# A change to a kernel

A Trainium2 kernel in raw Bass. Each change is traced through the code before it is run; then its result is given, and at the end why.

## The inputs

From the reference program:

~~~python
kernel_name = 'mk_prb_d1_jaxref_r8_6c5516'
~~~

The reference program's inputs, by name, type and shape:

~~~text
L0_attn_hidden_states: float32 [4, 1024, 128]
L0_attn_Wq: float32 [128, 128]
L0_attn_bq: float32 [128]
L0_attn_Wk: float32 [32, 128]
L0_attn_bk: float32 [32]
L0_attn_Wv: float32 [32, 128]
L0_attn_bv: float32 [32]
L0_attn_Wo: float32 [128, 128]
L0_attn_bo: float32 [128]
L0_ffn_w_gate: int32 [384, 128]
L0_ffn_w_up: int32 [384, 128]
L0_ffn_w_down: int32 [128, 384]
~~~

## The kernel

This version passes the check below. Parts that the changes do not touch are left out, as marked.

~~~python
import itertools
from contextlib import ExitStack
import concourse.bass as bass
from concourse import mybir
F32 = mybir.dt.float32
BF16 = mybir.dt.bfloat16
I32 = mybir.dt.int32
ALU = mybir.AluOpType
ACT = mybir.ActivationFunctionType
AX = mybir.AxisListType
B, T, D = 4, 1024, 128
H, G = 16, 4
HD = D // H
KV = H // G
HID = 384
P = 128
W = 512
NT = T // P
NTT = B * NT
NG = B * KV
PARTS = 3
# ... lines 22 to 25 left out
PAIRS = G // 2
NH = T // W
HT = NT // NH
STEPS = NH * NT
HW = W // 2
SLOTS = 2
HU = G * HT * 2
AU = NH * HU
PER = AU // STEPS
LEAD = 48
# ... lines 36 to 38 left out
SG = G * STEPS
CH = T * B // NG
CT = CH // P
FC = HID // P
VC = 32
SCALE = HD ** -0.5
DEQUANT = 1.0 / 127.0
EPS = 1e-5
C_S0, C_Q, C_S1 = 0, 2 * D, 3 * D
C_V = C_S1 + 2 * 64
C_O = C_V + 32
C_ALL = C_O + D
B_S0, B_S1, B_Q, B_V = 0, 2, 4, 5
ORDER = (0, 1, 3, 7, 6, 4, 2, 5)
ROTATED = (1, 3, 5, 7, 0, 2, 4, 6)
# ... lines 54 to 67 stand in the diff
          10: (GATE, 2), 11: (UP, 2), 13: (NEG_T, 0), 16: (CTX, 1)}
FOR_NEXT = ((GATE, 0), (UP, 0), (GATE, 1), (UP, 1), (GATE, 2), (UP, 2), (NEG_T, 0))
MIDDLE = (GATE, UP, DOWN, PROJ)
OUTS = 2 * B
def output_steps(u):
    return {9: (STAGE, u), 12: (PROJ, 2 * u), 14: (PROJ, 2 * u + 1)}
OUT_AT = {KV * (b + 1) + 1 + h: output_steps(2 * b + h) for b in range(B - 1) for h in range(2)}
# ... lines 75 to 77 left out
def step_order(g, s):
    units = [(MAX, n) for n in range(PER * s + LEAD, PER * (s + 1) + LEAD) if g < NG - 1 or n < AU]
# ... lines 80 to 83 left out
def group_order(g):
    if g < 0:
        return [(MAX, AU + LEAD + i) for i in range(PER)]
# ... lines 87 to 92 left out
def unit(a):
    h, r = divmod(a, AU // NH)
# ... lines 95 to 112 left out
def attention_swiglu(nc, x, wf, wi, biases, bo, tables, tables_last, identity, select, out):
# ... lines 114 to 117 left out
    with ExitStack() as ctx:
        def sb(name, shape, dt=F32):
            return ctx.enter_context(nc.sbuf_tensor(name, shape, dt))
        def sem(name):
            return ctx.enter_context(nc.semaphore(name))
        def sems(name, n=2):
            return [sem(f"{name}{i}") for i in range(n)]
# ... lines 125 to 127 left out
        wf_sb = sb("wf_sb", [P, C_ALL])
        wi_sb = sb("wi_sb", [P, 3 * HID], I32)
        w_ffn = sb("w_ffn", [P, 3 * HID])
# ... lines 131 to 135 left out
        xn_T = sb("xn_T", [P, B * T])
        ctx_all = sb("ctx_all", [P, NT, NG, G * HD])
        v_all = sb("v_all", [P, NT, NG, HD])
# ... lines 139 to 149 left out
        neg_max = sb("neg_max", [P, 2 * 2, PARTS, PAIRS * HT], BF16)
        neg_max_T = sb("neg_max_T", [PARTS * G * HT, P], BF16)
        th = sb("th", [P, FC, CH])
        gu = sb("gu", [P, FC, 2 * CH])
        gated = sb("gated", [P, FC, CH])
        hid = sb("hid", [P, FC, CH])
        rec = sb("rec", [P, NH, HT, G])
        stats = sb("stats", [P, NTT, 6])
        mv = sb("mv", [P, NTT, 2])
        sums = sb("sums", [P, 2, NT])
        centre = sb("centre", [P, NT])
        ve = sb("ve", [P, NTT])
        sd = sb("sd", [P, NTT])
        rc = sb("rc", [P, NTT])
        nw = sb("nw", [P, NTT])
        rstd = sb("rstd", [P, NTT])
        shift = sb("shift", [P, NTT])
        xn = sb("xn", [P, B, NT, D])
        t1, t2 = (probs[:, 0, 2 * i:2 * i + 2, :].rearrange("p a c -> p (a c)") for i in range(2))
        rot, res = (ctx_all[:, i * NT // 2:(i + 1) * NT // 2, :, :].rearrange("p t g c -> p (t g c)")[:, 0:T]
                    for i in range(2))
        part = sb("part", [P, 2, PARTS, T], BF16)
        v_T = sb("v_T", [P, T])
        raw = [sb("raw0", [P, 2, T])[:, :, :],
               xn[:, 0:2, :, :].rearrange("p n t d -> p n (t d)"),
               xn[:, 2:4, :, :].rearrange("p n t d -> p n (t d)"), sb("raw", [P, 2, T])[:, :, :]]
        ctx_T = v_T
# ... lines 177 to 183 stand in the diff
            return banks[:, 4 + (slot - LEAD - 1) % FIRST_RING, :]
        def first_slot(a):
            return a + (a > NEG_BEHIND)
# ... lines 187 to 193 stand in the diff
        w_later_in = sem("w_later_in")
        const_in = sem("const_in")
        ffn_in = sem("ffn_in")
        ones_set = sem("ones_set")
        ones_done = sem("ones_done")
        stat = sem("stat")
        sum_done = sem("sum_done")
        eps_done = sem("eps_done")
        rope_last_in = sem("rope_last_in")
        sd_done = sem("sd_done")
# ... lines 204 to 208 left out
        xnt_done = sem("xnt_done")
        proj_ps = sem("proj_ps")
        rope_mul = sem("rope_mul")
        rope_sum = sem("rope_sum")
# ... lines 213 to 219 stand in the diff
        q_dma = sems("q_dma", B)
        k_stored = sems("k_stored")
        q_stored_too = sems("q_stored_too")
        vt_ps = sem("vt_ps")
        vt_done = sem("vt_done")
        v_ps = sem("v_ps")
        v_done = sem("v_done")
        w_done = sem("w_done")
# ... lines 228 to 230 left out
        select_done = sem("select_done")
        twin_in = sems("twin_in", B)
        bo_added = sem("bo_added")
        qa_loaded = sems("qa_loaded")
        qc_loaded = sems("qc_loaded")
# ... lines 236 to 247 left out
        ffn_up = sem("ffn_up")
        gu_done = sem("gu_done")
# ... lines 250 to 266 left out
        end_T_done = sem("end_T_done")
        NEG = 4
        NEG_ROWS = PARTS * PAIRS * HT
        Q_STEPS = 7
# ... lines 271 to 277 stand in the diff
        def normalise(eng, ops, b, done, halves=1):
            for t in range(NT):
                n = b * NT + t
                last = ops.tensor_scalar(xn[:, b, t, :], y_all[:, n, :], rstd[:, n:n + 1], shift[:, n:n + 1],
                                         ALU.mult, ALU.add)
                if (t + 1) % (NT // halves) == 0:
                    last.then_inc(done, 1)
        HALF = [slice(h * W, (h + 1) * W) for h in range(2)]
        END = [slice(i * HW, (i + 1) * HW) for i in range(2)]
        END_T = HT // 2
        @block.sync
        def _(sp):
            def load_x(b, tiles):
                sp.dma_start(y_all[:, b * NT + tiles.start:b * NT + tiles.stop, :],
                             x[b].rearrange("(t p) d -> p t d", p=P)[:, tiles, :]).then_inc(x_in[b], 16)
            load_x(0, slice(0, NT))
            load_x(1, slice(0, HT))
            for b in range(2, B):
                load_x(b, slice(0, NT))
            sp.dma_start(wf_sb[:, C_Q:C_ALL], wf[:, C_Q:C_ALL]).then_inc(w_later_in, 16)
            sp.dma_start(rope_last[:, :, :], tables_last).then_inc(rope_last_in, 16)
            def load_k(g, k_buf, loaded):
                for e in range(2):
# ... lines 301 to 304 left out
                    sp.dma_start(k_buf[e * E_ROWS:e * E_ROWS + MAX_ROW, :], rows).then_inc(loaded, 16)
            def load_q(g, q_buf, loaded):
                for e in range(2):
# ... lines 308 to 312 left out
                    rows = slice(e * E_ROWS, e * E_ROWS + MAX_ROW)
                    if q_buf in qa:
                        sp.dma_start(q_buf[rows, :, :], heads).then_inc(loaded, 16)
                    else:
                        for h in range(NH):
                            sp.dma_start(q_buf[rows, h, :, :], heads[:, :, h * W:(h + 1) * W]).then_inc(loaded, 16)
# ... lines 319 to 321 left out
            def load_neg(g, h, par):
                sp.wait_ge(neg_T_done, NH * g + h + 1)
                for e in range(2):
                    rows = qc[par][e * E_ROWS + MAX_ROW:e * E_ROWS + SCORE_ROW, h, :, :]
                    sp.dma_start(rows.rearrange("n a c -> n (a c)"),
                                 neg_max_T[e * NEG_ROWS:(e + 1) * NEG_ROWS, :]).then_inc(neg_loaded, 16)
            def store_first(n):
                for i, (in_k, in_q) in enumerate(BLOCKS):
                    if in_k == n:
                        sp.dma_start(k_rows[i, :, :], part[:, 0, n, :]).then_inc(k_stored[0], 16)
                    if in_q == n:
                        sp.dma_start(q_rows[0, i, :, :], part[:, 0, n, :]).then_inc(q_stored_too[0], 16)
            def store_last(n):
                for i, (in_k, in_q) in enumerate(BLOCKS):
                    if in_k == n:
                        sp.dma_start(k_later[:, i, :, :],
                                     part[G * HD:P, 1, n, :]).then_inc(k_stored[1], 16)
                    if in_q == n:
# ... lines 340 to 346 stand in the diff
            sp.wait_ge(select_done, 2 * (1 + PAIRS))
            for e in range(2):
                rows = slice(e * E_ROWS, e * E_ROWS + MAX_ROW)
                sp.dma_start(kc[0][rows, :], ka[0][rows, :]).then_inc(qc_loaded[0], 16)
                for h in range(NH):
# ... lines 352 to 359 stand in the diff
            sp.wait_ge(q_stored_too[0], BLOCK_DMAS)
            load_parts(1, qa[1], ka[1], qa_loaded[1])
            load_neg(0, 0, 0)
            for b in range(1, B):
                load_twins(b)
            def group(g, par, left):
                if left > 1:
                    sp.wait_ge(pv_done, STEPS * g + SLOTS)
                    load_parts(g + 1, qc[1 - par], kc[1 - par], qc_loaded[1 - par])
                load_neg(g, 1, par)
                if g == 0:
                    sp.wait_ge(q_step, Q_STEPS)
                    for n in range(PARTS):
                        store_last(n)
                if g == 1:
                    sp.wait_ge(k_stored[1], BLOCK_DMAS)
                    sp.wait_ge(q_stored_too[1], BLOCK_DMAS)
                if left > 2:
                    sp.wait_ge(a_ready, AU * (g + 1))
                    if (g + 2) % KV == 0:
                        sp.wait_ge(q_dma[(g + 2) // KV], BLOCK_DMAS)
# ... lines 381 to 385 left out
            for u in range(2 * OUTS):
                sp.wait_ge(o_done, u + 1)
                sp.dma_start(out[u // 4, (u % 4) * HW:(u % 4 + 1) * HW, :].rearrange("(t p) d -> p t d", p=P),
                             y_all[:, u * HT // 2:(u + 1) * HT // 2, :]).then_inc(out_stored, 16)
            sp.wait_ge(out_stored, 16 * 2 * OUTS)
        @block.gpsimd
        def _(pool):
            for i in range(2):
                for e in range(2):
                    nc.gpsimd.memset(kc[i][e * E_ROWS + 32:(e + 1) * E_ROWS, :], 1.0).then_inc(ones_set, 1)
            pool.wait_ge(ones_set, 4)
            pool.sem_inc(hid_done, FC)
# ... lines 398 to 407 stand in the diff
            for b in range(2, B):
                normalise(pool, nc.gpsimd, b, xn_done_pool)
# ... lines 410 to 416 stand in the diff
                    pool.wait_ge(twin_in[i], TWIN_DMAS)
                table = rope if i else rope_last
                nc.gpsimd.tensor_tensor(rows, rows, table[:, 0, :], ALU.mult).then_inc(q_step, 1)
                nc.gpsimd.tensor_tensor(twin, twin, table[:, 1, :], ALU.mult).then_inc(q_step, 1)
                pool.wait_ge(q_step, n + 2)
            def high_later(i):
                slot, n = (i + 1) % 2, Q_STEPS * i
                rows, twin = (raw[i][:, k, :] for k in range(2))
                nc.gpsimd.tensor_tensor(rows, rows, twin, ALU.add).then_inc(q_step, 1)
                if i in (1, 2):
                    pool.wait_ge(k_stored[i - 1], BLOCK_DMAS)
                    pool.wait_ge(q_stored_too[i - 1], BLOCK_DMAS)
                    pool.wait_ge(select_ps, 2 * (1 + PAIRS))
# ... lines 430 to 432 left out
                nc.gpsimd.tensor_copy(part[:, slot, 0, :], rows).then_inc(q_step, 1)
                pool.wait_ge(q_step, n + 4)
            def low_later(i):
                slot, n = (i + 1) % 2, Q_STEPS * i
                rows, twin = (raw[i][:, k, :] for k in range(2))
                nc.gpsimd.tensor_tensor(twin, rows, part[:, slot, 0, :], ALU.subtract).then_inc(q_step, 1)
                pool.wait_ge(q_step, n + 5)
                nc.gpsimd.tensor_copy(part[:, slot, 1, :], twin).then_inc(q_step, 1)
                pool.wait_ge(q_step, n + 6)
                nc.gpsimd.tensor_tensor(part[:, slot, 2, :], twin, part[:, slot, 1, :],
                                        ALU.subtract).then_inc(q_step, 1)
# ... lines 444 to 496 left out
            def store_later(b):
                for i, (_, n) in enumerate(BLOCKS):
                    pool.dma_start(q_rows[b, i, :, :], part[:, (b + 1) % 2, n, :]).then_inc(q_dma[b], 16)
# ... lines 500 to 524 left out
        def _(act):
            act.dma_start(ident[:, :], identity).then_inc(ident_in, 16)
            act.dma_start(wf_sb[:, 0:C_Q], wf[:, 0:C_Q]).then_inc(w_in, 16)
            act.dma_start(y_all[:, NT + HT:2 * NT, :],
                          x[1].rearrange("(t p) d -> p t d", p=P)[:, HT:NT, :]).then_inc(x_in[1], 16)
            act.dma_start(bias_sb[:, :], biases).then_inc(const_in, 16)
            act.dma_start(rope[:, :, :], tables).then_inc(const_in, 16)
            act.dma_start(select_sb[:, :], select.bitcast(BF16)).then_inc(select_in, 16)
            act.dma_start(wi_sb[:, :], wi).then_inc(ffn_in, 16)
            act.dma_start(bo_sb[:, :], bo.partition_broadcast(P)).then_inc(bo_in, 16)
            act.sem_inc(exp_done, G)
            def root(tiles, n):
                act.wait_ge(stat, n)
                nc.scalar.activation(sd[:, tiles], ve[:, tiles], ACT.Sqrt).then_inc(sd_done, 1)
# ... lines 539 to 545 stand in the diff
                nc.scalar.activation(part[:, 0, 0, HALF[h]], rot[:, HALF[h]], ACT.Copy).then_inc(part_hi, 1)
            def split_mid(h):
                act.wait_ge(part_res, h + 1)
                nc.scalar.activation(part[:, 0, 1, HALF[h]], res[:, HALF[h]], ACT.Copy).then_inc(part_mid, 1)
# ... lines 550 to 557 stand in the diff
                nc.scalar.activation(rows, select_bank(i), ACT.Copy).then_inc(select_done, 1)
            def copy_neg(g, h, ps):
                act.wait_ge(neg_T_ps, NH * g + h + 1)
                nc.scalar.activation(neg_max_T[:, :], ps.bitcast(BF16)[0:PARTS * G * HT, 0:P],
                                     ACT.Copy, scale=-1.0).then_inc(neg_T_done, 1)
            def copy_ctx_T(u, ps):
# ... lines 564 to 566 left out
                nc.scalar.activation(ctx_T[:, (u % 2) * W:(u % 2 + 1) * W], ps, ACT.Copy).then_inc(ctx_T_done, 1)
            def exps(g, s, heads):
                for j in heads:
                    if j == 0:
                        act.wait_ge(pv_done, STEPS * g + s + 1)
# ... lines 572 to 629 stand in the diff
            def group(g, left):
                slot = ring_slots(g)
                for s in range(1, STEPS + (left > 1)):
                    after = (g + (s + 1) // STEPS, (s + 1) % STEPS)
# ... lines 634 to 638 left out
                    for kind, n in todo:
                        if kind == GATE:
                            act.wait_ge(hid_done, FC * (g + 1) + n + 1)
                            act.wait_ge(ffn_up, 2 * (FC * (g + 1) + n) + 1)
                            nc.scalar.activation(th[:, n, :], bank(slot)[:, 0:CH], ACT.Tanh,
                                                 scale=0.5).then_inc(gu_done, 1)
                            nc.scalar.activation(gu[:, n, 0:CH], bank(slot)[:, 0:CH], ACT.Copy).then_inc(gu_done, 1)
                        if kind == UP:
                            act.wait_ge(ffn_up, 2 * (FC * (g + 1) + n) + 2)
                            nc.scalar.activation(gu[:, n, CH:2 * CH], bank(slot)[:, 0:CH],
                                                 ACT.Copy).then_inc(gu_done, 1)
# ... lines 650 to 654 left out
                    if more:
                        exps(*after, range(n_ahead, G))
                    if s % NT == NT - 1:
                        act.wait_ge(pv_done, STEPS * g + s + 1 + SLOTS)
                        if more:
                            nc.scalar.activation(acc_sb[:, s // NT, :], acc_ps[:, :], ACT.Copy).then_inc(acc_copied, 1)
                        else:
                            for i in range(2):
                                nc.scalar.activation(acc_sb[:, s // NT, END[i]], acc_ps[:, END[i]],
                                                     ACT.Copy).then_inc(end_copied, 1)
                if left == 1:
                    act.wait_ge(o_ps, 2 * (OUTS - 2))
                    for i in range(2):
                        act.wait_ge(end_T_ps, i + 1)
                        nc.scalar.activation(ctx_T[:, W + i * HW:W + (i + 1) * HW], bank(slot + 2 + i)[:, 0:HW],
                                             ACT.Copy).then_inc(end_T_done, 1)
            exps(0, 1, range(G))
# ... lines 672 to 674 left out
        def _(dve):
            dve.sem_inc(normed, 1)
            dve.sem_inc(acc_copied, 1)
            for i in range(2):
                nc.vector.memset(v_grp[i][:, :, :], 0.0)
            nc.vector.memset(neg_max[:, :, :, :], 0.0)
            nc.vector.memset(nought[:, :], 0.0)
# ... lines 682 to 698 stand in the diff
                nc.vector.reciprocal(rc[:, tiles], sd[:, tiles]).then_inc(newton, 1)
                dve.wait_ge(newton, n + 1)
                nc.vector.tensor_tensor(nw[:, tiles], ve[:, tiles], rc[:, tiles], ALU.mult).then_inc(newton, 1)
                dve.wait_ge(newton, n + 2)
                nc.vector.tensor_tensor(nw[:, tiles], nw[:, tiles], rc[:, tiles], ALU.mult).then_inc(newton, 1)
                dve.wait_ge(newton, n + 3)
                nc.vector.tensor_scalar(nw[:, tiles], nw[:, tiles], -0.5, 1.5, ALU.mult, ALU.add).then_inc(newton, 1)
                dve.wait_ge(newton, n + 4)
                nc.vector.tensor_tensor(rstd[:, tiles], nw[:, tiles], rc[:, tiles], ALU.mult).then_inc(newton, 1)
                dve.wait_ge(newton, n + 5)
                nc.vector.scalar_tensor_tensor(shift[:, tiles], mv[:, tiles, 0], -1.0, rstd[:, tiles], ALU.mult,
                                               ALU.mult).then_inc(rstd_done, 1)
            def rotate(h, n):
                dve.wait_ge(proj_ps, 2 * h + n + 1)
# ... lines 713 to 726 stand in the diff
                nc.vector.tensor_tensor(rot[:, HALF[h]], t1[:, HALF[h]], t2[:, HALF[h]], ALU.add)\
                    .then_inc(rope_sum, 1)
            def rest_of_high(h):
                dve.wait_ge(rope_sum, h + 1)
# ... lines 731 to 755 stand in the diff
                col = (j % 2 * PAIRS + j // 2) * HT + t
                nc.vector.tensor_reduce(out=mx[:, h, col, k:k + 1], in_=ps, op=ALU.max,
                                        axis=AX.X).then_inc(max_done, 1)
            def max_rows(g, h):
                dve.wait_ge(max_done, HU * (NH * g + h + 1))
                nc.vector.tensor_tensor(row_max[:, h, :], mx[:, h, :, 0], mx[:, h, :, 1],
                                        ALU.max).then_inc(row_done, 1)
            def maximum(g, a, ps):
                reduce_max(g, a, ps)
                if (a + 1) % HU == 0:
                    half = (a + 1) // HU - 1
                    dve.wait_ge(neg_step, NEG * (NH * g + half - 1))
                    max_rows(g + half // NH, half % NH)
            for a in range(LEAD):
                if a == 1:
                    root(slice(2 * NT, NTT), 2)
                reduce_max(0, a, first_bank(first_slot(a)))
                if a == HU - 1:
                    max_rows(0, 0)
            def add_ffn(g, t, ps):
                dve.wait_ge(bo_added, g // KV + 1)
                dve.wait_ge(ffn_down, CT * (g + 1) + t + 1)
                chunk = y_all[:, CT * g + t, :]
                nc.vector.tensor_tensor(chunk, chunk, ps[:, 0:D], ALU.add).then_inc(y_done, 1)
            def normalise_context(g, h, ps):
                ps = ps.rearrange("p (t j c) -> p t j c", t=HT, j=G)
# ... lines 782 to 784 left out
                nc.vector.tensor_tensor(context_half(g, h), ps[:, :, :, 0:HD],
                                        rec[:, h, :, :].unsqueeze(3).to_broadcast([P, HT, G, HD]),
                                        ALU.mult).then_inc(normed, 1)
            def normalise_end(i, ps):
                ps = ps[:, 0:HW].rearrange("p (t j c) -> p t j c", t=END_T, j=G)
                tiles = slice(i * END_T, (i + 1) * END_T)
                dve.wait_ge(end_ps, i + 1)
                nc.vector.reciprocal(rec[:, NH - 1, tiles, :], ps[:, :, :, HD]).then_inc(end_rec, 1)
# ... lines 793 to 796 left out
            def add_attention(u, ps):
                dve.wait_ge(o_ps, u + 1)
                piece = y_all[:, u * HT // 2:(u + 1) * HT // 2, :]
                nc.vector.tensor_tensor(piece, piece, ps[:, 0:HW].rearrange("p (t d) -> p t d", d=D),
                                        ALU.add).then_inc(o_done, 1)
# ... lines 802 to 817 left out
            for i in range(PER):
                maximum(0, LEAD + i, bank(i - PER))
# ... lines 820 to 822 left out
        def _(pe):
            pe.sem_inc(pv_done, SLOTS)
            pe.sem_inc(ffn_down, CT)
            def keep_busy(n):
                for _ in range(n):
                    nc.tensor.matmul(acc_ps[:, 0:P], ident[:, :], ident[:, :], start=True, stop=True)
            pe.wait_ge(ident_in, 16)
            keep_busy(IDLE_X)
            pe.wait_ge(w_in, 16)
            def transpose_xn(b, h):
                if b == 0:
                    pe.wait_ge(xn_done, h + 1)
                else:
# ... lines 836 to 849 stand in the diff
                    last = nc.tensor.matmul(s_ps[32 * b:32 * b + 32, n, h, :], wf_sb[:, c:c + 32],
                                            xn_T[:, b * T + h * W:b * T + (h + 1) * W], start=True, stop=True)
                return last
            for h in range(2):
                transpose_xn(0, h)
            for h in range(2):
                pe.wait_ge(xnt_done, h + 1)
                for n in range(2):
                    project(C_S0, 0, n, h).then_inc(proj_ps, 1)
            def replicate(h, n):
                if n == 0:
                    pe.wait_ge(part_hi, h + 1)
# ... lines 862 to 882 stand in the diff
                rows = slice(j % 2 * E_ROWS, j % 2 * E_ROWS + MAX_ROW)
                nc.tensor.matmul(ps, qa[par][rows, j // 2, t * P:(t + 1) * P],
                                 ka[par][rows, k * W:(k + 1) * W], start=True, stop=True).then_inc(a_ready, 1)
# ... lines 886 to 890 left out
            def scores(g, par, s, j):
                kt, h = s % NT, s // NT
                u = G * s + j
                if kt == 0 and j == 0:
                    pe.wait_ge(neg_loaded, (NH * g + h + 1) * 2 * 16)
                if score_before(g, u) is None:
                    pe.wait_ge(max_done, AU * g + AU - 1 + u - TAIL_U - 1)
                else:
                    pe.wait_ge(exp_done, SG * g + score_before(g, u) + 1 + G)
# ... lines 900 to 908 stand in the diff
                if a == HU:
                    pe.wait_ge(select_done, 2 * (1 + PAIRS))
                if a >= FIRST_RING:
                    pe.wait_ge(max_done, a + 1 - FIRST_RING + (NEG_BEHIND < a <= NEG_BEHIND + FIRST_RING))
                if a == NEG_BEHIND + FIRST_RING:
                    pe.wait_ge(neg_T_done, 1)
# ... lines 915 to 973 stand in the diff
                    pe.wait_ge(v_grp_done, g + 1)
                if kt == 0:
                    pe.wait_ge(acc_copied, NH * g + h + 1)
                pe.wait_ge(exp_done, SG * g + G * (s + 1) + G)
                for j in range(G):
                    last = nc.tensor.matmul(acc_ps[VC * j:VC * (j + 1), :], v_grp[par][:, kt, :],
                                            probs[:, s % SLOTS, j, :], start=(kt == 0), stop=(kt == NT - 1))
                last.then_inc(pv_done, 1)
            def ffn_down_proj(g, t, ps):
                pe.wait_ge(hid_done, FC * (g + 2))
                for c in range(FC):
                    last = nc.tensor.matmul(ps[:, 0:D], hid[:, c, t * P:(t + 1) * P],
                                            w_ffn[:, 2 * HID + c * D:2 * HID + (c + 1) * D],
                                            start=(c == 0), stop=(c == FC - 1))
                last.then_inc(ffn_down, 1)
            def transpose_context(g, h, ps):
                pe.wait_ge(acc_copied, NH * g + h + 2)
                for t in range(HT):
                    last = nc.tensor.transpose(ps[:, t * P:(t + 1) * P], acc_sb[:, h, t * P:(t + 1) * P],
                                               ident[:, :])
                last.then_inc(ctx_ps, 1)
            def transpose_stage(u, ps):
                b, h = u // 2, u % 2
                pe.wait_ge(normed, NH * (KV * b + KV - 1) + h + 2)
                for t in range(HT):
                    last = nc.tensor.transpose(ps[:, t * P:(t + 1) * P],
                                               ctx_all[:, h * HT + t, b * KV:(b + 1) * KV, :]
                                               .rearrange("p g c -> p (g c)"), ident[:, :])
                last.then_inc(ctx_T_ps, 1)
            def transpose_end(i, ps):
                pe.wait_ge(end_copied, i + 1)
                for t in range(END_T):
                    c = i * HW + t * P
                    last = nc.tensor.transpose(ps[:, t * P:(t + 1) * P], acc_sb[:, NH - 1, c:c + P], ident[:, :])
                last.then_inc(end_ps, 1)
            def stage_end(i, ps):
                pe.wait_ge(end_normed, i + 1)
                for t in range(END_T):
                    last = nc.tensor.transpose(ps[:, t * P:(t + 1) * P],
# ... lines 1013 to 1015 left out
            def project_out(u, ps):
# ... lines 1017 to 1020 left out
                for t in range(HT // 2):
                    c = u % 4 * HW + t * P
                    last = nc.tensor.matmul(ps[:, t * D:(t + 1) * D], ctx_T[:, c:c + P], wf_sb[:, C_O:C_O + D],
# ... lines 1024 to 1046 left out
            def take(g, par, slot, order, before):
                last = slot_before(g, slot)
# ... lines 1049 to 1082 left out
            def group(g, pair, par, left):
                order, before = group_order(g), group_order(g - 1)
# ... lines 1085 to 1118 left out
def kernel(**inputs):
# ... lines 1120 to 1131 left out
    def sets(q, k):
        first, last = np.concatenate([q[:FIRST_Q * HD], k]), q[FIRST_Q * HD:]
# ... lines 1134 to 1139 left out
    tiles = [np.concatenate([q] + [k] * (B - 1)) for q, k in (last[0:2], last[2:4])]
# ... lines 1141 to 1170 left out
~~~

## The check

Each version is built for the chip and then run in the instruction-level simulator with its race detector on. The run must end, and the outputs must be finite and agree with the reference within bounds. A version can fail by a data race, a semaphore race, a deadlock, NaN or inf, wrong values, a read of memory that it has not written, or a refusal by the build. The simulator fills memory that was never written with NaN and refuses most reads of bytes that still belong to an earlier tile. The race detector takes semaphore waits and drains, with what follows from them, as order. Queue order serves between TensorE's matmuls and transposes, except in the row-tile case below; on another engine it does not order a compute instruction's write after an earlier compute instruction's read, whatever the distance. It also counts as data races, when nothing orders them, two engines on one PSUM bank and 32-partition quadrant, reads included; two matmuls from different row tiles of one tiling mode into one bank and quadrant; and two Pool instructions in which different Q7 cores both read or both write the same 16 partitions, the cores being counted from each operand's start partition. A wait on an engine's compute instruction covers its earlier compute instructions. Most reads of SBUF or PSUM bytes last written under another tensor's name are refused, padding included.

## Change 1, to the kernel above

~~~diff
--- before.py
+++ after.py
@@ -54,14 +54,12 @@
 TWINS = (((0, 5), (1, 6)), ((5, 6), (0, 1)), ((6, 7), (7, 8)), ((7, 8), (6, 7)))
 assert all(ORDER[r] == ROTATED[ORDER[w]] for ws, rs in TWINS for w, r in zip(range(*ws), range(*rs)))
 FIRST_Q = H - G
-PROJECTED = (0, 1, 2, 3)
 LATER_IN = {0: 1, 2: 2, 4: 3}
 BIAS_IN = {1: 2, 3: 3}
-assert len(PROJECTED) == B
-PE_XN, PE_FFN, PE_S1, PE_V = (2, 4, 10, 12, 14, 16), (5, 7, 9), (18, 20, 22, 24), (26, 28)
-PE_VT, PE_Q = (33, 35), (30, 32, 37, 39, 41, 43)
-IDLE_X, IDLE_PARTS = 20, (3, 3, 0, 4, 2, 4)
-NEG_BEHIND = HU + 4
+PE_XN, PE_FFN, PE_Q1, PE_V = (2, 4, 12, 14, 16, 18), 6, (8, 10), (20, 22)
+PE_S1, PE_VT, PE_Q = (24, 26, 28, 30), (32, 34), (36, 38, 40, 42)
+IDLE_X, IDLE_PARTS = 20, (3, 3, 0)
+NEG_BEHIND = HU + 5
 MAX, GATE, UP, DOWN, NEG_T, CTX, STAGE, PROJ = "max", "gate", "up", "down", "neg_T", "ctx", "stage", "proj"
 CTX_END, STAGE_END = "ctx_end", "stage_end"
 JOB_AT = {1: (DOWN, 0), 2: (DOWN, 1), 3: (GATE, 0), 4: (UP, 0), 5: (NEG_T, 1), 6: (GATE, 1), 7: (UP, 1), 8: (CTX, 0),
@@ -177,7 +175,8 @@
         acc_ps = ctx.enter_context(nc.psum_tensor("acc_ps", [P, W], F32))
         banks = ctx.enter_context(nc.psum_tensor("banks", [P, S_BANKS + RING, W], F32))
         s_ps = banks[:, 0:4, :].rearrange("p (n h) w -> p n h w", n=2)
-        xnt_banks = (banks[:, 0, :], acc_ps[:, :])
+        def xnt_bank(b, h):
+            return banks[:, 2 + h, :] if b == 1 else (banks[:, 0, :], acc_ps[:, :])[h]
         def bank(slot):
             return banks[:, ring_bank(slot), :]
         def first_bank(slot):
@@ -187,7 +186,7 @@
         def select_bank(i):
             return banks[:, (6, 4, 5, 1, 2, 3)[i], :]
         def first_ffn_bank(c):
-            return banks[:, (2, 3, 1)[c], :]
+            return (banks[:, 0, :], acc_ps[:, :], banks[:, 1, :])[c]
         x_in = sems("x_in", B)
         ident_in = sem("ident_in")
         w_in = sem("w_in")
@@ -213,7 +212,7 @@
         part_hi = sem("part_hi")
         part_res = sem("part_res")
         part_mid = sem("part_mid")
-        part_lo = sems("part_lo")
+        part_lo = sem("part_lo")
         q_ps = sem("q_ps")
         raw_done = sem("raw_done")
         q_step = sem("q_step")
@@ -271,7 +270,10 @@
         DMAS = 16 * 2 * 2
         DMAS_C = 16 * 2 * (NH + 1)
         BLOCK_DMAS = 16 * len(BLOCKS)
+        X_DMAS = (16, 32, 16, 16)
+        SUMS = 2 * HT + 2
         TWIN_DMAS = 16 * len(TWINS)
+        RAW_Q, RAW_LAST = {1: 1, 2: 4, 3: 5}, (2, 3)
         block = ctx.enter_context(nc.Block())
         def context_half(g, h):
             return ctx_all[:, h * HT:(h + 1) * HT, g, :].rearrange("p t (j d) -> p t j d", j=G)
@@ -340,7 +342,7 @@
                         sp.dma_start(q_last[:, i, :, :],
                                      part[0:G * HD, 1, n, :]).then_inc(q_stored_too[1], 16)
             def load_twins(b):
-                sp.wait_ge(raw_done, 2 + b)
+                sp.wait_ge(raw_done, RAW_Q[b])
                 for (w0, w1), (r0, r1) in TWINS:
                     sp.dma_start(raw[b][w0 * H:w1 * H, 1, :], raw[b][r0 * H:r1 * H, 0, :]).then_inc(twin_in[b], 16)
             sp.wait_ge(ones_set, 4)
@@ -352,8 +354,7 @@
                     sp.dma_start(qc[0][rows, h, :, :], qa[0][rows, :, h * W:(h + 1) * W]).then_inc(qc_loaded[0], 16)
             sp.wait_ge(part_hi, 2)
             sp.wait_ge(part_mid, 2)
-            for h in range(2):
-                sp.wait_ge(part_lo[h], 1)
+            sp.wait_ge(part_lo, 2)
             for n in range(PARTS):
                 store_first(n)
             sp.wait_ge(k_stored[0], BLOCK_DMAS)
@@ -398,10 +399,6 @@
             pool.wait_ge(ffn_in, 16)
             for n, scale in ((slice(0, 2 * HID), DEQUANT), (slice(2 * HID, 3 * HID), 0.5 * DEQUANT)):
                 nc.gpsimd.tensor_scalar(w_ffn[:, n], wi_sb[:, n], scale, None, ALU.mult).then_inc(w_done, 1)
-            pool.wait_ge(part_res, 1)
-            pool.wait_ge(part_mid, 1)
-            nc.gpsimd.tensor_tensor(part[:, 0, 2, HALF[0]], res[:, HALF[0]], part[:, 0, 1, HALF[0]],
-                                    ALU.subtract).then_inc(part_lo[0], 1)
             pool.wait_ge(rstd_done, 2)
             normalise(pool, nc.gpsimd, 1, xn_done_pool)
             pool.wait_ge(rstd_done, 3)
@@ -410,7 +407,7 @@
             def rotate_later(i):
                 n = Q_STEPS * i
                 rows, twin = (raw[i][:, k, :] for k in range(2))
-                pool.wait_ge(raw_done, 2 + i)
+                pool.wait_ge(raw_done, RAW_Q[i] if i else RAW_LAST[1])
                 if i == 0:
                     pool.wait_ge(rope_last_in, 16)
                 else:
@@ -539,7 +536,7 @@
             def copy_xn_T(b):
                 for h in range(2):
                     act.wait_ge(xnt_ps, 2 * b + h + 1)
-                    nc.scalar.activation(xn_T[:, b * T + h * W:b * T + (h + 1) * W], xnt_banks[h],
+                    nc.scalar.activation(xn_T[:, b * T + h * W:b * T + (h + 1) * W], xnt_bank(b, h),
                                          ACT.Copy).then_inc(xnt_done, 1)
             def split_high(h):
                 act.wait_ge(rope_sum, h + 1)
@@ -550,8 +547,9 @@
             def copy_later(i, n):
                 k = 0 if i else n
                 col = B_Q if i else B_S1 + n
-                act.wait_ge(q_ps, 2 + i if i else n + 1)
-                nc.scalar.activation(raw[i][:, k, :], s_ps[:, n, :, :].rearrange("p a c -> p (a c)"), ACT.Identity,
+                made = RAW_Q[i] if i else RAW_LAST[n]
+                act.wait_ge(q_ps, made)
+                nc.scalar.activation(raw[i][:, k, :], s_ps[:, made % 2 if made > 1 else 1, :, :].rearrange("p a c -> p (a c)"), ACT.Identity,
                                      bias=bias_sb[:, col:col + 1]).then_inc(raw_done, 1)
             def copy_rows(i, rows):
                 act.wait_ge(select_ps, i + 1)
@@ -572,58 +570,65 @@
                     act.wait_ge(scores_ready, SG * g + G * s + j + 1)
                     nc.scalar.activation(probs[:, s % SLOTS, j, :], banks[:, score_bank(g, G * s + j), :], ACT.Exp,
                                          scale=SCALE).then_inc(exp_done, 1)
-            def root_later(tiles, made, n):
-                act.wait_ge(made, n)
-                nc.scalar.activation(sd[:, tiles], ve[:, tiles], ACT.Sqrt).then_inc(sd_done, 1)
+            def root_later(tiles, n, i):
+                act.wait_ge(eps_done, i)
+                root(tiles, n)
             def sum_tiles(b):
-                act.wait_ge(x_in[b], 32)
-                for t in range(NT):
+                k, n = (b - 1) * HT, (b - 1) * SUMS
+                act.wait_ge(x_in[b], X_DMAS[b])
+                for t in range(HT):
                     nc.scalar.activation(xn[:, b, t, :], y_all[:, b * NT + t, :], ACT.Identity,
-                                         accum_out=sums[:, 0, t:t + 1]).then_inc(sum_done, 1)
-                act.wait_ge(sum_done, NT)
-                nc.scalar.activation(centre[:, :], sums[:, 0, :], ACT.Copy, scale=-1.0 / D).then_inc(sum_done, 1)
-                nc.scalar.activation(mv[:, b * NT:(b + 1) * NT, 0], sums[:, 0, :], ACT.Copy,
+                                         accum_out=sums[:, 0, k + t:k + t + 1]).then_inc(sum_done, 1)
+                act.wait_ge(sum_done, n + HT)
+                nc.scalar.activation(centre[:, k:k + HT], sums[:, 0, k:k + HT], ACT.Copy,
+                                     scale=-1.0 / D).then_inc(sum_done, 1)
+                nc.scalar.activation(mv[:, b * NT:b * NT + HT, 0], sums[:, 0, k:k + HT], ACT.Copy,
                                      scale=1.0 / D).then_inc(sum_done, 1)
-            def sum_squares(b):
-                act.wait_ge(sum_done, NT + 2)
-                for t in range(NT):
+            def sum_squares(b, tiles):
+                k = (b - 1) * HT
+                act.wait_ge(sum_done, (b - 1) * SUMS + HT + 2)
+                for t in tiles:
                     nc.scalar.activation(xn[:, b, t, :], y_all[:, b * NT + t, :], ACT.Square,
-                                         bias=centre[:, t:t + 1], accum_out=sums[:, 1, t:t + 1]).then_inc(sum_done, 1)
+                                         bias=centre[:, k + t:k + t + 1],
+                                         accum_out=sums[:, 1, k + t:k + t + 1]).then_inc(sum_done, 1)
             root(slice(0, NT), 2 * NT + 1)
             sum_tiles(1)
+            sum_squares(1, range(HT))
             copy_xn_T(0)
-            sum_squares(1)
+            root_later(slice(NT, 2 * NT), 3 * NT + 2, 1)
+            sum_tiles(2)
             split_high(0)
+            sum_squares(2, range(HT // 2))
             split_mid(0)
-            root_later(slice(NT, 2 * NT), eps_done, 1)
+            sum_squares(2, range(HT // 2, HT))
+            split_high(1)
             copy_rows(0, ka[0][:, HALF[0]])
-            split_high(1)
             copy_rows(1, qa[0][:, 0, HALF[0]])
             split_mid(1)
             copy_rows(2, qa[0][:, 1, HALF[0]])
             copy_rows(3, ka[0][:, HALF[1]])
             for i in range(PAIRS):
                 copy_rows(4 + i, qa[0][:, i, HALF[1]])
-            root(slice(2 * NT, NTT), 6 * NT + 2)
+            root_later(slice(2 * NT, NTT), 6 * NT + 3, 2)
             copy_xn_T(1)
             nc.scalar.preload_act_table(ACT.Exp)
             for c in range(FC):
                 act.wait_ge(ffn_up, 2 * (c + 1))
                 nc.scalar.activation(th[:, c, :], first_ffn_bank(c)[:, 0:CH], ACT.Tanh, scale=0.5).then_inc(gu_done, 1)
                 nc.scalar.activation(gu[:, c, :], first_ffn_bank(c), ACT.Copy).then_inc(gu_done, 2)
+            act.wait_ge(const_in, 32)
+            copy_later(1, 0)
             for b in range(2, B):
                 copy_xn_T(b)
-            act.wait_ge(const_in, 32)
-            for n in range(2):
-                copy_later(0, n)
             act.wait_ge(vt_ps, 1)
             nc.scalar.activation(v_T[:, :], s_ps[:, 0, :, :], ACT.Identity,
                                  bias=bias_sb[:, B_V:B_V + 1]).then_inc(vt_done, 1)
-            copy_later(1, 1)
+            for n in range(2):
+                copy_later(0, n)
             act.wait_ge(v_ps, 1)
-            nc.scalar.activation(v_all[:, :, :, :], s_ps[:, 0, :, :], ACT.Copy).then_inc(v_done, 1)
+            nc.scalar.activation(v_all[:, :, :, :], s_ps[:, 1, :, :], ACT.Copy).then_inc(v_done, 1)
             copy_neg(0, 0, first_bank(NEG_BEHIND + 1))
-            copy_later(2, 1)
+            copy_later(2, 0)
             copy_later(3, 0)
             act.wait_ge(rope_sum, 2)
             exps(0, 0, range(G))
@@ -682,17 +687,23 @@
             dve.drain()
             for i in range(2):
                 nc.vector.memset(v_grp[i][:, :, HD:HD + 1], 1.0).then_inc(ones_done, 1)
-            def token_stats(b):
-                dve.wait_ge(x_in[b], 16)
-                for n in range(b * NT, (b + 1) * NT):
+            def token_stats(tiles):
+                b = tiles.start // NT
+                dve.wait_ge(x_in[b], X_DMAS[b])
+                for n in tiles:
                     nc.vector.bn_stats(stats[:, n, :], y_all[:, n, :]).then_inc(stat, 1)
-            def aggregate(b, before):
-                dve.wait_ge(stat, before + NT)
-                for n in range(b * NT, (b + 1) * NT):
+            def aggregate(tiles, before):
+                dve.wait_ge(stat, before)
+                for n in tiles:
                     nc.vector.bn_aggr(mv[:, n, :], stats[:, n, :]).then_inc(stat, 1)
             def add_eps(tiles, before):
                 dve.wait_ge(stat, before)
                 nc.vector.tensor_scalar(ve[:, tiles], mv[:, tiles, 1], EPS, None, ALU.add).then_inc(stat, 1)
+            def add_eps_sums(b):
+                k = (b - 1) * HT
+                dve.wait_ge(sum_done, b * SUMS)
+                nc.vector.tensor_scalar(ve[:, b * NT:b * NT + HT], sums[:, 1, k:k + HT], 1.0 / D, EPS, ALU.mult,
+                                        ALU.add).then_inc(eps_done, 1)
             def root(tiles, i):
                 n = 5 * i
                 dve.wait_ge(sd_done, i + 1)
@@ -713,14 +724,16 @@
                 nc.vector.scalar_tensor_tensor((t1, t2)[n][:, HALF[h]], s_ps[:, n, h, :],
                                                bias_sb[:, B_S0 + n:B_S0 + n + 1], rope[:, n, HALF[h]], ALU.add,
                                                ALU.mult).then_inc(rope_mul, 1)
-            token_stats(0)
-            aggregate(0, 0)
+            token_stats(range(NT))
+            aggregate(range(NT), NT)
             add_eps(slice(0, NT), 2 * NT)
             root(slice(0, NT), 0)
             dve.wait_ge(rstd_done, 1)
             normalise(dve, nc.vector, 0, xn_done, halves=2)
-            token_stats(2)
-            aggregate(2, 2 * NT + 1)
+            token_stats(range(NT + HT, 2 * NT))
+            aggregate(range(NT + HT, 2 * NT), 2 * NT + 1 + HT)
+            add_eps_sums(1)
+            add_eps(slice(NT + HT, 2 * NT), 3 * NT + 1)
             dve.wait_ge(const_in, 32)
             def rope_half(h):
                 dve.wait_ge(rope_mul, 2 * (h + 1))
@@ -731,25 +744,28 @@
                 dve.wait_ge(part_hi, h + 1)
                 nc.vector.tensor_tensor(res[:, HALF[h]], rot[:, HALF[h]], part[:, 0, 0, HALF[h]],
                                         ALU.subtract).then_inc(part_res, 1)
+            def low(h):
+                dve.wait_ge(part_res, h + 1)
+                dve.wait_ge(part_mid, h + 1)
+                nc.vector.tensor_tensor(part[:, 0, 2, HALF[h]], res[:, HALF[h]], part[:, 0, 1, HALF[h]],
+                                        ALU.subtract).then_inc(part_lo, 1)
             rotate(0, 0)
             rotate(0, 1)
             rope_half(0)
             rotate(1, 0)
             rest_of_high(0)
             rotate(1, 1)
-            dve.wait_ge(sum_done, 2 * NT + 2)
-            nc.vector.tensor_scalar(ve[:, NT:2 * NT], sums[:, 1, :], 1.0 / D, EPS, ALU.mult, ALU.add)\
-                .then_inc(eps_done, 1)
+            low(0)
             rope_half(1)
             root(slice(NT, 2 * NT), 1)
             rest_of_high(1)
-            token_stats(3)
-            dve.wait_ge(part_res, 2)
-            dve.wait_ge(part_mid, 2)
-            nc.vector.tensor_tensor(part[:, 0, 2, HALF[1]], res[:, HALF[1]], part[:, 0, 1, HALF[1]],
-                                    ALU.subtract).then_inc(part_lo[1], 1)
-            aggregate(3, 4 * NT + 1)
-            add_eps(slice(2 * NT, NTT), 6 * NT + 1)
+            token_stats(range(2 * NT + HT, 3 * NT))
+            low(1)
+            aggregate(range(2 * NT + HT, 3 * NT), 3 * NT + 2 + HT)
+            token_stats(range(3 * NT, NTT))
+            aggregate(range(3 * NT, NTT), 5 * NT + 2)
+            add_eps_sums(2)
+            add_eps(slice(2 * NT + HT, NTT), 6 * NT + 2)
             def reduce_max(g, a, ps):
                 dve.wait_ge(a_ready, AU * g + a + 1)
                 h, j, t, k = unit(a % AU)
@@ -836,14 +852,21 @@
                     pe.wait_ge(xn_done_pool, b)
                 if b == 1 and h == 0:
                     pe.wait_ge(rope_mul, 1)
+                if b == 1:
+                    pe.wait_ge(select_done, 2 * (1 + PAIRS))
+                if b == 2:
+                    pe.wait_ge(gu_done, 3 * (h + 1))
                 if b >= 1:
                     pe.wait_ge(xnt_done, 2 * b + h - 1)
                 for t in range(HT):
-                    last = nc.tensor.transpose(xnt_banks[h][:, t * P:(t + 1) * P], xn[:, b, h * HT + t, :],
+                    last = nc.tensor.transpose(xnt_bank(b, h)[:, t * P:(t + 1) * P], xn[:, b, h * HT + t, :],
                                                ident[:, :])
                 last.then_inc(xnt_ps, 1)
             def project(c, b, n, h):
                 return nc.tensor.matmul(s_ps[:, n, h, :], wf_sb[:, c + n * D:c + (n + 1) * D],
+                                        xn_T[:, b * T + h * W:b * T + (h + 1) * W], start=True, stop=True)
+            def project_q(b, n, h):
+                return nc.tensor.matmul(s_ps[:, n, h, :], wf_sb[:, C_Q:C_Q + D],
                                         xn_T[:, b * T + h * W:b * T + (h + 1) * W], start=True, stop=True)
             def project_tiles(n, h, columns):
                 for b, c in enumerate(columns):
@@ -862,21 +885,33 @@
                 elif n == 1:
                     pe.wait_ge(part_mid, h + 1)
                 else:
-                    pe.wait_ge(part_lo[h], 1)
+                    pe.wait_ge(part_lo, h + 1)
                 for i in range(1 + PAIRS):
                     c = (PARTS * i + n) * P
                     last = nc.tensor.matmul(select_bank((1 + PAIRS) * h + i), select_sb[:, c:c + P],
                                             part[:, 0, n, HALF[h]], start=(n == 0), stop=(n == PARTS - 1))
                     if n == PARTS - 1:
                         last.then_inc(select_ps, 1)
+            def ffn_in(chunk, n, c, ps):
+                nc.tensor.matmul(ps, w_ffn[:, n * HID + c * P:n * HID + (c + 1) * P],
+                                 xn_T[:, chunk * CH:(chunk + 1) * CH], start=True, stop=True).then_inc(ffn_up, 1)
+            def first_ffn(c):
+                for n in range(2):
+                    ffn_in(0, n, c, first_ffn_bank(c)[:, n * CH:(n + 1) * CH])
             pe.wait_ge(xnt_done, 2)
             pe.wait_ge(select_in, 16)
             for h in range(2):
                 if h == 1:
                     pe.wait_ge(rope_mul, 2 * NH)
                 for n in range(PARTS):
-                    keep_busy(IDLE_PARTS[PARTS * h + n])
+                    if h == 0:
+                        keep_busy(IDLE_PARTS[n])
                     replicate(h, n)
+                    if h == 0 and n == PARTS - 1:
+                        pe.wait_ge(w_done, 1)
+                        first_ffn(0)
+                    if h == 1 and n == 0:
+                        first_ffn(1)
             def max_unit(par, a, ps):
                 h, j, t, k = unit(a)
                 t += h * HT
@@ -900,9 +935,6 @@
                 rows = slice(j % 2 * E_ROWS, j % 2 * E_ROWS + SCORE_ROW)
                 nc.tensor.matmul(banks[:, score_bank(g, u), :], kc[par][rows, kt * P:(kt + 1) * P],
                                  qc[par][rows, h, j // 2, :], start=True, stop=True).then_inc(scores_ready, 1)
-            def ffn_in(chunk, n, c, ps):
-                nc.tensor.matmul(ps, w_ffn[:, n * HID + c * P:n * HID + (c + 1) * P],
-                                 xn_T[:, chunk * CH:(chunk + 1) * CH], start=True, stop=True).then_inc(ffn_up, 1)
             for a in range(LEAD):
                 if a in (0, 2, 4):
                     pe.wait_ge(select_done, 2 + a // 2)
@@ -915,59 +947,65 @@
                 max_unit(0, a, first_bank(first_slot(a)))
                 if a in PE_XN:
                     transpose_xn(1 + PE_XN.index(a) // 2, PE_XN.index(a) % 2)
-                if a in PE_FFN:
-                    c = PE_FFN.index(a)
-                    if c == 0:
-                        pe.wait_ge(w_done, 1)
-                        pe.wait_ge(select_done, 2 * (1 + PAIRS))
-                    for n in range(2):
-                        ffn_in(0, n, c, first_ffn_bank(c)[:, n * CH:(n + 1) * CH])
-                if a in PE_S1:
-                    n, h = divmod(PE_S1.index(a), 2)
-                    if a == PE_S1[0]:
+                if a == PE_FFN:
+                    first_ffn(FC - 1)
+                if a in PE_Q1:
+                    h = PE_Q1.index(a)
+                    if h == 0:
                         pe.wait_ge(w_later_in, 16)
-                        pe.wait_ge(xnt_done, 2 * B)
-                        pe.wait_ge(gu_done, 3 * FC)
-                    c = C_S1 + 64 * n
-                    last = project_tiles(n, h, [c] + [c + 32] * (B - 1))
+                        pe.wait_ge(xnt_done, 4)
+                    last = project_q(1, 1, h)
                     if h == 1:
                         last.then_inc(q_ps, 1)
                 if a in PE_V:
                     h = PE_V.index(a)
                     if h == 0:
-                        pe.wait_ge(raw_done, 1)
+                        pe.wait_ge(xnt_done, 2 * B)
+                        pe.wait_ge(gu_done, 3 * FC)
                     last = project_tiles(0, h, [C_V] * B)
                     if h == 1:
                         last.then_inc(vt_ps, 1)
+                if a in PE_S1:
+                    n, h = divmod(PE_S1.index(a), 2)
+                    if h == 0 and n == 0:
+                        pe.wait_ge(raw_done, RAW_Q[1])
+                    if h == 0 and n == 1:
+                        pe.wait_ge(vt_done, 1)
+                    c = C_S1 + 64 * n
+                    last = project_tiles(1 - n, h, [c] + [c + 32] * (B - 1))
+                    if h == 1:
+                        last.then_inc(q_ps, 1)
                 if a in PE_VT:
                     h = PE_VT.index(a)
                     if h == 0:
                         pe.wait_ge(vt_done, 1)
+                        pe.wait_ge(raw_done, RAW_LAST[0])
                     for t in range(h * HT, (h + 1) * HT):
-                        last = nc.tensor.transpose(s_ps[:, 0, t // 4, t % 4 * P:(t % 4 + 1) * P],
+                        last = nc.tensor.transpose(s_ps[:, 1, t // 4, t % 4 * P:(t % 4 + 1) * P],
                                                    v_T[:, t * P:(t + 1) * P], ident[:, :])
                     if h == 1:
                         last.then_inc(v_ps, 1)
                 if a in PE_Q:
-                    b, h = 1 + PE_Q.index(a) // 2, PE_Q.index(a) % 2
-                    n = 1 if b < B - 1 else 0
-                    if h == 0:
-                        if b < B - 1:
-                            pe.wait_ge(raw_done, 1 + b)
-                        else:
-                            pe.wait_ge(v_done, 1)
-                    last = nc.tensor.matmul(s_ps[:, n, h, :], wf_sb[:, C_Q:C_Q + D],
-                                            xn_T[:, b * T + h * W:b * T + (h + 1) * W], start=True, stop=True)
+                    b, h = 2 + PE_Q.index(a) // 2, PE_Q.index(a) % 2
+                    if h == 0 and b == 2:
+                        pe.wait_ge(raw_done, RAW_LAST[1])
+                    if h == 0 and b == 3:
+                        pe.wait_ge(v_done, 1)
+                    last = project_q(b, b - 2, h)
                     if h == 1:
                         last.then_inc(q_ps, 1)
                 if a == NEG_BEHIND:
                     pe.wait_ge(max_done, a - 1)
                     transpose_neg(0, 0, first_bank(NEG_BEHIND + 1))
-            pe.wait_ge(raw_done, B + 1)
-            pe.wait_ge(w_done, 2)
-            pe.wait_ge(qc_loaded[0], DMAS_C)
-            for j in range(G):
-                scores(0, 0, 0, j)
+                if a >= LEAD - G:
+                    j = a - LEAD + G
+                    if j == 0:
+                        pe.wait_ge(raw_done, RAW_Q[2])
+                        pe.wait_ge(w_done, 2)
+                        pe.wait_ge(qc_loaded[0], DMAS_C)
+                    if j == 2:
+                        pe.wait_ge(raw_done, RAW_Q[3])
+                    scores(0, 0, 0, j)
             def weigh(g, par, s):
                 kt, h = s % NT, s // NT
                 if s == 0:
~~~

### Trace

1. The diff, hunk by hunk.
 - Constants: the PE_* schedule; `NEG_BEHIND` = 37 with HU = 32 (was 36).
 - `xnt_bank`: batch 1 goes to banks 2 and 3, the others to bank 0 and `acc_ps`. `first_ffn_bank`: bank 0, `acc_ps`, bank 1.
 - `part_lo` becomes one semaphore. `X_DMAS`, `SUMS` = 10, `RAW_Q` = {1:1, 2:4, 3:5} and `RAW_LAST` = (2, 3) are new.
 - SP: `load_twins` and the `part_lo` wait. Pool: the low-part subtract is removed; `rotate_later` waits change.
 - ACT: `copy_xn_T`, `copy_later` (reads of `s_ps`), half-batch sums for batches 1 and 2, and a new order.
 - DVE: statistics over tile ranges, `add_eps_sums`, `low`.
 - PE: `transpose_xn` waits, `project_q`, early `first_ffn`, reordered V, S1, VT and Q, scores inside the LEAD loop.

2. Do the `stat` counts still fit? Batch 0 gives 8, 16, then 17. Four tiles of batch 1 make 21, and `2 * NT + 1 + HT` is 21. Aggregation makes 25, the eps add 26, and ACT waits for `3 * NT + 2` = 26. Batch 2's four tiles make 30, equal to `3 * NT + 2 + HT`; aggregation makes 34; batch 3 makes 42 = `5 * NT + 2`, then 50 = `6 * NT + 2`, then 51 = `6 * NT + 3`. All agree.

3. Do the `sum_done` counts fit? Each batch gives 4 sums, 2 scalings and 4 squares, which is 10. For batch 1 the waits are 4, 6 and 10; for batch 2 they are 14, 16 and 20. Columns are 0–3 and 4–7 of `sums` and `centre`, whose last dimension is 8. `ve` columns 8–11 and 16–19 come from `add_eps_sums`; 12–15 and 20–31 from `add_eps`. Batch 1 has two x DMAs, and `X_DMAS[1]` is 32. This closes.

4. Could ACT and DVE block each other? ACT does the root of batch 0, sums 1, `copy_xn_T(0)`, root 1, sums 2, then `split_high(0)`. DVE reaches `rope_half(0)` without needing anything after that point; it then needs `part_hi` 1 and, in `low(0)`, `part_mid` 1, which ACT issues before `split_high(1)`. DVE's `rope_half(1)` follows `low(0)`, so `rope_sum` 2 arrives. `low(1)` waits for `part_mid` 2, which ACT issues after two `copy_rows` that need only PE's half 0. No cycle appears here.

5. Early FFN banks. Does `first_ffn(0)` overwrite bank 0 while DVE reads it? It follows `replicate(0, 2)`, which waits `part_lo` 1; `low(0)` comes after both `rotate(1, ·)` on DVE, and a wait on an engine's compute instruction covers its earlier compute instructions. `acc_ps` in `first_ffn(1)` follows `xnt_done` 2. `first_ffn(2)` at a = 6 uses bank 1, after `select_done` 6 waited for at a = 2. Batch 1's transposes into banks 2 and 3 have the same wait. Batch 2's transposes wait for `gu_done` 3 and 6, each `c` giving 1 + 2. Closed.

6. `copy_later` and its producers. ACT's order is `copy_later(1, 0)`, the xn copies, the v_T copy, `copy_later(0, 0)`, `copy_later(0, 1)`, v_all, `copy_neg`, `copy_later(2, 0)`, `copy_later(3, 0)`. So `raw_done` is 1, 2, 3, 4, 5 in that order, matching `RAW_Q` and `RAW_LAST`. PE's `q_ps` is 1 at a = 10, 2 at 26, 3 at 30, 4 at 38 and 5 at 42. The counts agree.

7. Do the halves of `s_ps` agree as well? The reader uses `s_ps[:, made % 2 if made > 1 else 1, :, :]`: made 1 reads half 1, made 2 half 0, made 3 half 1, made 4 half 0, made 5 half 1. The writers:
 - q_ps 1: `project_q(1, 1, h)`, half 1. Agrees.
 - q_ps 2: S1 with n = 0, `project_tiles(1 - n, ...)`, half 1. The reader takes half 0.
 - q_ps 3: S1 with n = 1, half 0. The reader takes half 1.
 - q_ps 4 and 5: `project_q(b, b - 2, h)`, halves 0 and 1. Agree.
 The two S1 reads are crossed. The PE waits confirm the intended halves: S1 n = 0 waits `RAW_Q[1]`, which frees half 1; S1 n = 1 waits `vt_done`, which frees half 0; VT waits `RAW_LAST[0]` and then writes half 1.

8. What orders the crossed read of half 0? ACT's `copy_later(0, 0)` waits only `q_ps` 2, posted at a = 26, and reads banks 0 and 1 over all partitions. PE writes those banks at a = 28 and 30 after `vt_done` 1, which ACT posted before this copy. Between a = 26 and a = 30 the other printed PE waits are on `max_done`, and the printed DVE loop for those units waits on `a_ready`; neither carries `raw_done` 2. The first printed PE wait for it is at a = 32. So ACT's read and PE's write of the same banks and quadrants are unordered. The Trainium skill's PSUM page says two engines on one bank and quadrant are not arbitrated and raise a collision.

9. The second crossed read: `copy_later(0, 1)` waits `q_ps` 3 and reads half 1 (banks 2 and 3). PE's VT at a = 32 needs `raw_done` only at 2, posted before that copy, and then transposes into half 1. PE waits for `raw_done` 3 only at a = 36. This is a second unordered pair. Apart from order, `raw[0][:, 0]` would get V's projection, or part of the second S1 tile, instead of the first, so values are wrong too.

10. The rest, briefly. The neg transpose at a = 37 uses slot 38 and waits `max_done` 36, which covers unit 35 in slot 35; if the ring is three banks, that is the earlier occupant. At a = 40 PE waits `neg_T_done`, and ACT reaches `copy_neg` after `v_ps` at a = 34, so no cycle. Scores begin at a = 44; `score_before` and `TAIL_U` are left out, so their waits cannot be evaluated. `raw[1]`, over `xn` batches 0 and 1, is written after `q_ps` 1, past their transposes.

11. Weighing: the crossed halves are certain from the printed lines. The missing order between ACT's read at `raw_done` 2 and PE's S1 write at a = 28 is met before any output can be compared, so a data race on PSUM banks 0 and 1 is forecast. Wrong values would stand behind it. No earlier deadlock was found in the printed waits.

Verdict before the run: it fails with a data race (chance of passing: 3 in 100).

### Result

The version failed with a data race.

~~~text
PsumBankConflict: PSUM bank conflict (core 0): Activation READ(banks) and the earlier PE WRITE(banks) both use PSUM bank 1, partitions 0-31, and nothing orders them: the earlier instruction is PE instruction #134 and engine Activation is only synchronized with PE instructions through #131.
Prior Instruction I-6767 :  PE Matmult wait:S[vt_done]>=1 out=[dt.float32@banks_set:[[3584, 32], [1, 512]]] in=[dt.float32@xn_T_set:[[4096, 128], [1, 512]], dt.float32@wf_sb_set+448:[[672, 128], [1, 32]]] start_tensor_calc=True stop_tensor_calc=True tile_size=(128, 32) tile_position=(0, 0) 
Current Instruction I-1275 : ACT Activation wait:S[q_ps]>=2 out=[dt.float32@raw0_set:[[2048, 128], [1, 1024]]] in=[dt.float32@banks_set:[[3584, 128], [1, 1024]], dt.float32@bias_sb_set+2:[[6, 128], [1, 1]], 1, 0] func=ActivationFunctionType.Identity  update:S[raw_done]++1
~~~

## Trying a fix

Steps 7 and 8 found this fault: `q_ps` 2 is the Activation read through `copy_later(0, 0)`, and `vt_done` 1 marks PE #134, the first S1 matmul with n = 1 into half 0. The repair must make the reader's half follow the writers; the PE waits already assume that, so only the index changes, which also cures step 9.

~~~diff
--- before.py
+++ after.py
@@ -550,5 +550,6 @@
                 made = RAW_Q[i] if i else RAW_LAST[n]
                 act.wait_ge(q_ps, made)
-                nc.scalar.activation(raw[i][:, k, :], s_ps[:, made % 2 if made > 1 else 1, :, :].rearrange("p a c -> p (a c)"), ACT.Identity,
+                half = (1, 1, 0, 0, 1)[made - 1]
+                nc.scalar.activation(raw[i][:, k, :], s_ps[:, half, :, :].rearrange("p a c -> p (a c)"), ACT.Identity,
                                      bias=bias_sb[:, col:col + 1]).then_inc(raw_done, 1)
             def copy_rows(i, rows):
~~~

The five reads now take halves 1, 1, 0, 0, 1, as written. VT waits for `raw_done` 2 before reusing half 1, batch 2's projection waits for 3 before reusing half 0, and batch 3's waits for `v_done`. No count changes. The remaining risk is a fault hidden behind the first, most likely in the scores moved into the LEAD loop, whose bank map is left out, or in left-out Pool lines; a pass is more likely than not. Chance of passing: 84 in 100.

The patched version passed the check.

The run confirms the index repair: with halves 1, 1, 0, 0, 1 for `made` 1 to 5, the outputs agree and no order is missing in the simulator; the patched version was not run on a chip. The patch cures the fault. It adds no wait and gives up no overlap or part of the change. The same line mends the crossed read of step 9, which no run showed alone, and no other printed place needs mending.

## Why change 1 failed

The deciding rule, in the check and in the Trainium skill's PSUM page, is that two engines may not use one bank and quadrant at once. Before the change, S1 tile `n` was written to and read from half `n`, and PE waited for `raw_done` 1 and 2 before it reused halves 0 and 1. The change writes tile `n` into half `1 - n` and moves the reuse waits with it, but the copy's index still comes out as half `n`.

A chip would be harmed: an overlap raises an error and spoils reads, and without one the copy still takes another tile (not run).

The trace in hindsight. Step 7 decided it by setting each reader's half beside its writer's, and step 8 named the pair that the message reports; both hold. Step 9's second pair, `copy_later(0, 1)` against VT in half 1, holds in the printed code, but no run shows it; the patched version has neither crossing. Step 10 rested on left-out lines: `FIRST_RING` for "At a = 40" and the ring of three, and `score_before` and `TAIL_U` for the scores. The patched version's pass settles those doubts for the simulator only.

To carry over. When a change reorders tiles through shared PSUM halves, list for every tile the half written and the half read, then check that the reuse wait guards that same half.
